# A change to a kernel

A Trainium2 kernel in raw Bass. Each change is traced through the code before it is run; then its result is given, and at the end why.

## The inputs

From the reference program:

~~~python
kernel_name = 'mk_hybrid_d1_jaxref_r4_156df9'
~~~

The reference program's inputs, by name, type and shape:

~~~text
L0_attn_a_x: float32 [2, 2048, 256]
L0_attn_a_Wq: float32 [16, 256, 16]
L0_attn_a_Wk: float32 [16, 256, 16]
L0_attn_a_Wv: float32 [16, 256, 16]
L0_attn_b_in_proj_w: float32 [8, 1024, 256]
L0_attn_b_conv_w: float32 [8, 512, 1, 4]
L0_attn_b_conv_b: float32 [8, 512]
L0_attn_b_out_proj_w: float32 [8, 256, 512]
L0_attn_b_router_w1: float32 [128, 256]
L0_attn_b_router_w2: float32 [8, 128]
L0_ffn_weight: float32 [256, 256]
~~~

## The kernel

This version passes the check below. Parts that the changes do not touch are left out, as marked.

~~~python
from contextlib import ExitStack
import numpy as np
import concourse.bass as bass
from concourse import mybir
F32 = mybir.dt.float32
F32R = mybir.dt.float32r
BF16 = mybir.dt.bfloat16
ALU = mybir.AluOpType
ACT = mybir.ActivationFunctionType
AX = mybir.AxisListType
P = 128
BATCH, SEQ, EMB = 2, 2048, 256
TOK = BATCH * SEQ
TILES = TOK // P
SBLK = TOK // 512
KC = EMB // P
HEADS, DH = 16, 16
GRP = 4
NGRP = HEADS // GRP
QBLK = SEQ // 512
KTILES = SEQ // P
EXPERTS, INNER, TAPS, RH = 8, 512, 4, 128
CCH = INNER // P
EPS = 1e-5
SCORE_SCALE = float(DH) ** -0.5
NEG = -1e30
SPLIT_Q = (0, 0, 0, 1, 1, 2)
SPLIT_K = (0, 1, 2, 0, 1, 0)
QK_ROWS = DH * len(SPLIT_Q)
MAX_ROWS = 3 * GRP
S_ROWS = QK_ROWS + MAX_ROWS
class Chain:
    def __init__(self, eng, sem, base=0):
        self.eng, self.sem, self.base, self.n = eng, sem, base, 0
    def __call__(self, ins):
        ins.then_inc(self.sem, 1)
        self.n += 1
        self.eng.wait_ge(self.sem, self.base + self.n)
def pipeline(eng, step):
    with eng.Fori(0, SBLK // 2 - 2) as h:
        for j in range(2):
            step(h * 2 + j, j, 3)
# ... lines 43 to 62 stand in the diff
    def hi(self, i, j):
        return self.xt_hi[:, j] if self.outputs is None else self.outputs[0][:, :, bass.ds(i * 512, 512)]
# ... lines 65 to 115 stand in the diff
        for c in range(KC):
            for t in range(4):
                ins = pe.transpose(self.ps_t[:, c, t * P:(t + 1) * P], self.xn[:, j, t, c * P:(c + 1) * P],
                                   self.env["ident"][:])
        ins.then_inc(self.transposed_s, 1)
    def high(self, act, i, j):
        act.wait_ge(self.transposed_s, i + 1 + 2)
        if self.used is not None:
            act.wait_ge(self.used, (i + 1) * self.per)
        act.activation(self.hi(i, j), self.ps_t[:], ACT.Copy).then_inc(self.high_done_s, 1)
    def low(self, dve, i, j):
        dve.wait_ge(self.high_done_s, i + 1)
        dve.tensor_tensor(self.lo(i, j), self.ps_t[:], self.hi(i, j).bitcast(F32), ALU.subtract)\
           .then_inc(self.low_done_s, 1)
    def wait_parts(self, pe, i):
        pe.wait_ge(self.low_done_s, i + 1 + 1)
def load_qk(sp, env, qk_parts, b, g):
    for t, (buf, split) in enumerate(((env["q"][b], SPLIT_Q), (env["k"][b], SPLIT_K))):
        for r, p in enumerate(split):
            src = qk_parts[t, p, bass.ts(g, GRP * DH), b * SEQ:(b + 1) * SEQ]
            sp.dma_start(buf[DH * r:DH * (r + 1)], src.rearrange("(j d) t -> d j t", d=DH))\
              .then_inc(env["qk_loaded"][b], 16)
def phase_project(nc, env, consts, x, wq_t, wk_t, wv_t, wf_t, qk_parts):
    with ExitStack() as ctx:
        def sb(name, shape, dt=F32):
            return ctx.enter_context(nc.sbuf_tensor("pj_" + name, shape, dt))
        def ps(name, shape):
            return ctx.enter_context(nc.psum_tensor("pj_" + name, shape, F32))
        def sem(name):
            return env["sem"]("pj_" + name)
        res, v_all = env["res"], env["v_all"]
        part = sb("part", [P, 2, 4, 3, 512], BF16)
        w_raw = sb("w_raw", [P, 3, KC, EMB])
        w_hi = sb("w_hi", [P, 3, KC, EMB], F32R)
        w_lo = sb("w_lo", [P, 3, KC, EMB], F32R)
        rest = sb("rest", [P, 4, 512])
        ps_p = ps("ps_p", [P, 6, 512])
# ... lines 153 to 159 stand in the diff
            sem("projected"), sem("first"), sem("rest"), sem("mid"), sem("low"))
        norm = Norm(env, "pj_n", sb, ps, projected, 6)
        v_done, stored = sem("v_done"), env["stored"]
        f_loaded, f_summed, f_total, f_chain = sem("f_loaded"), sem("f_summed"), sem("f_total"), sem("f_chain")
        with nc.Block() as block:
            @block.sync
            def _(sp):
                for j in range(2):
# ... lines 168 to 174 stand in the diff
                load_x(1)
                for name, (src, _, _) in consts.items():
                    sp.dma_start(env[name][:], src).then_inc(env["const_loaded"], 16)
                for s in range(2, SBLK):
                    load_x(s)
                sp.dma_start(f_raw[:], wf_t.rearrange("(c p) n -> p c n", p=P)).then_inc(f_loaded, 16)
                def step(i, p, left):
                    for j in range(4):
                        dst = qk_parts[j // 2, :, (j % 2) * P:(j % 2 + 1) * P, bass.ds(i * 512, 512)]
                        sp.wait_ge(low_done, i * 4 + j + 1 + 4)
                        sp.dma_start(dst.rearrange("a p t -> p a t"), part[:, p, j]).then_inc(stored[p], 16)
                    if left == SBLK // 2 - 2:
                        for j in range(2):
                            sp.wait_ge(stored[j], (i + 1) * 32 + 64)
                        load_qk(sp, env, qk_parts, 0, 0)
                pipeline(sp, step)
            @block.scalar
            def _(act):
# ... lines 193 to 199 stand in the diff
                    act.wait_ge(stored[p], (i - p) * 32 + 64)
                    for j in range(4):
                        act.wait_ge(projected, i * 6 + j + 1 + 12)
                        act.activation(part[:, p, j, 0], ps_p[:, j], ACT.Copy).then_inc(first_done, 1)
                    for j in range(2):
                        act.wait_ge(projected, i * 6 + j + 5 + 12)
                        act.activation(v_all[:, bass.ds(i * 4 + 2 * j, 2), :, :].rearrange("p a h d -> p (a h d)"),
                                       ps_p[:, 4 + j], ACT.Copy).then_inc(v_done, 1)
                    for j in range(4):
                        act.wait_ge(rest_done, i * 4 + j + 1 + 4)
                        act.activation(part[:, p, j, 1], rest[:, j], ACT.Copy).then_inc(mid_done, 1)
                pipeline(act, step)
            @block.gpsimd
            def _(pool):
                pool.sem_inc(low_done, 4)
                norm.constants(pool)
                for i in range(3):
                    norm.root_of(pool, i, i % 2)
                def step(i, p, left):
                    if left > 2:
                        norm.root_of(pool, i + 3, 1 - p)
                    for j in range(4):
                        pool.wait_ge(mid_done, i * 4 + j + 1)
                        pool.tensor_tensor(part[:, p, j, 2], rest[:, j], part[:, p, j, 1], ALU.subtract)\
                            .then_inc(low_done, 1)
                pipeline(pool, step)
            @block.vector
# ... lines 227 to 237 stand in the diff
                    if left > 0:
                        norm.low(dve, i + 1, 1 - p)
                    for j in range(4):
                        dve.wait_ge(first_done, i * 4 + j + 1)
# ... lines 242 to 248 stand in the diff
                link(dve.tensor_reduce(absum[:], f_raw[:], AX.XY, ALU.add, apply_absolute_value=True))
                dve.tensor_copy(abcopy[:], absum[:]).then_inc(f_summed, 1)
                dve.wait_ge(f_total, 1)
                link(dve.tensor_scalar(scale[:], norm.ps_t[:, 0, 0:1], 1.0 / (EMB * EMB), EPS, ALU.mult, ALU.max))
                link(dve.tensor_scalar(half[:], scale[:], 0.5, None, ALU.mult))
                link(dve.tensor_scalar(nhalf[:], scale[:], -0.5, None, ALU.mult))
                link(dve.tensor_scalar(below[:], f_raw[:], nhalf[:, 0:1], None, ALU.is_lt))
                dve.scalar_tensor_tensor(out=w_tern[:], in0=f_raw[:], scalar=half[:, 0:1], in1=below[:],
                                         op0=ALU.is_gt, op1=ALU.subtract)
            @block.tensor
            def _(pe):
                pe.sem_inc(norm.transposed_s, 2)
                pe.sem_inc(norm.low_done_s, 1)
                pe.sem_inc(projected, 12)
                pe.wait_ge(loaded_c, env["const_dmas"] * 16)
                norm.turn(pe, 0, 0)
                pe.wait_ge(w_lo_done, 1)
                def step(i, p, left):
                    if left > 0:
                        norm.turn(pe, i + 1, 1 - p)
                    norm.wait_parts(pe, i)
                    hi, lo = norm.xt_hi[:, p], norm.xt_lo[:, p]
                    for j in range(4):
# ... lines 272 to 280 left out
                    for j in range(2):
                        pe.wait_ge(v_done, i * 2 + j + 1)
                        for t in range(2):
                            n = 0
                            tok = slice((2 * j + t) * P, (2 * j + t + 1) * P)
                            for c in range(KC):
                                for a, b in ((hi, w_hi), (lo, w_hi), (hi, w_lo)):
                                    ins = pe.matmul(ps_p[:, 4 + j, t * EMB:(t + 1) * EMB], a[:, c, tok], b[:, 2, c],
# ... lines 289 to 292 left out
                pe.wait_ge(norm.low_done_s, SBLK + 1)
# ... lines 294 to 323 left out
def attention_order():
# ... lines 325 to 333 left out
    for x, (b, q, u) in enumerate(tiles):
        mine = ahead[x]
        cut = 1
        order += [("score", b, q, u, 0), ("score", b, q, u, 1)] + mine[:cut]
        if x:
            order.append(("value",) + tiles[x - 1])
# ... lines 340 to 346 left out
        if turn:
            order.append(("add",) + tiles[x - 2][:2])
    order += [("value",) + tiles[-1], ("copy",) + tiles[-1][:2], ("turn",) + tiles[-1][:2], ("add",) + tiles[-1][:2]]
    return order
def phase_attention(nc, env, qk_parts, max_rows):
    with ExitStack() as ctx:
        def sb(name, shape, dt=F32):
            return ctx.enter_context(nc.sbuf_tensor("at_" + name, shape, dt))
        sem = env["sem"]
        ident, identb, mask_q, mask_k = env["ident"], env["identb"], env["mask_q"], env["mask_k"]
        res, v_all = env["res"], env["v_all"]
# ... lines 358 to 367 left out
        zero = sb("zero", [P, 4, GRP])
# ... lines 369 to 377 left out
        n_score, n_value, n_block = kinds.count("score"), kinds.count("value"), BATCH * QBLK
# ... lines 379 to 397 left out
        with nc.Block() as block:
            @block.sync
            def _(sp):
                for j in range(2):
                    sp.wait_ge(env["stored"][j], (SBLK // 2 + 1) * 64)
# ... lines 403 to 413 left out
            def _(pool):
                for b in range(BATCH):
                    pool.memset(vb[b][:, :, :, DH:], 1.0).then_inc(v_ones, 1)
                pool.memset(zero[:], 0.0).then_inc(v_ones, 1)
# ... lines 418 to 422 left out
                def cut_max(n):
                    link = Chain(pool, lift_chain, n * 3)
                    pool.wait_ge(negated, n + 1)
                    link(pool.tensor_tensor(nm3[:, :, 0], nm[:], zero[:], ALU.add))
                    link(pool.tensor_tensor(nm_r[:], nm[:], nm3[:, :, 0], ALU.subtract))
                    link(pool.tensor_tensor(nm3[:, :, 1], nm_r[:], zero[:], ALU.add))
                    pool.tensor_tensor(nm3[:, :, 2], nm_r[:], nm3[:, :, 1], ALU.subtract).then_inc(nm_ready, 1)
# ... lines 430 to 434 left out
                with pool.Fori(0, NGRP) as g:
                    n_lift = v = 0
                    for step in order:
# ... lines 438 to 441 left out
                        elif kind == "value":
                            t, odd = divmod(v % (n_value // BATCH), 2)
                            if t < KTILES and odd:
# ... lines 445 to 451 left out
            def _(pe):
# ... lines 453 to 473 left out
                pe.sem_inc(exped, 2)
# ... lines 475 to 485 left out
                with pe.Fori(0, NGRP) as g:
                    s = k = v = n_lift = n_turn = 0
                    for step in order:
# ... lines 489 to 508 left out
                        elif kind == "value":
# ... lines 510 to 535 left out
            def _(act):
                with act.Fori(0, NGRP) as g:
                    s = n = k = 0
                    turn_slot = 0
                    for step in order:
                        kind, b, q = step[:3]
                        if kind == "score":
# ... lines 543 to 548 left out
                            act.activation(probs[:, unit % 2, h, 0:width], ps_s[:, s % S_BANKS, 0:width], ACT.Exp,
                                           scale=SCORE_SCALE).then_inc(exped, 1)
# ... lines 551 to 561 left out
            def _(dve):
                def max_step(step, slot, made):
                    _, b, q, qt, pair, ch = step
                    dve.wait_ge(slot_made, made + 1)
# ... lines 566 to 568 left out
                def negate(q, made):
                    dve.wait_ge(slot_read, made)
                    dve.tensor_reduce(nm[:], mx[:, q % 2, :, :, 0:q + 1], AX.X, ALU.max, negate=True)\
                       .then_inc(negated, 1)
                def fetch(slot, n, made):
                    dve.wait_ge(slot_made, made + 1)
                    dve.wait_ge(placed, n + 1)
                    dve.tensor_copy(lift_row[QK_ROWS:S_ROWS, :], slot_b[slot][QK_ROWS:S_ROWS, :]).then_inc(slot_read, 1)
                def place(b, q, made):
                    dve.wait_ge(slot_read, made)
# ... lines 579 to 581 left out
                dve.sem_inc(placed, 1)
# ... lines 583 to 596 left out
                with dve.Fori(0, NGRP) as g:
                    k = n_lift = n_turn = through = 0
                    for step in order:
                        kind, b, q = step[:3]
                        made = g * n_slot + n_pro + k
                        tile0 = b * KTILES + q * 4
                        if kind == "max":
                            max_step(step, k % 2, made)
                        elif kind == "negate":
                            negate(q, made)
                        elif kind == "lift":
                            fetch(k % 2, g * n_block + pro_lifts + n_lift, made)
# ... lines 609 to 612 left out
                        elif kind == "turn":
                            dve.wait_ge(slot_made, made + 1)
                            link = Chain(dve, turn_chain, g * n_block + n_turn)
                            o = ps_m[:, k % 2, 0].rearrange("p (t h d) -> p t h d", t=4, h=GRP)
                            link(dve.reciprocal(rden[:], o[:, :, :, DH]))
                            dve.tensor_tensor(gain[:], o[:, :, :, 0:DH],
                                              rden[:].unsqueeze(3).to_broadcast([P, 4, GRP, DH]), ALU.mult)\
                               .then_inc(slot_read, 1)
                            through = k + 1
                            n_turn += 1
                        elif kind == "add":
                            dve.wait_ge(slot_read, g * n_slot + n_pro + through)
                            r = res[:, tile0:tile0 + 4, bass.ts(g, GRP * DH)]
                            dve.tensor_tensor(r, r, gain[:].rearrange("p t h d -> p t (h d)"), ALU.add).then_inc(added, 1)
                        k += kind in SLOT_KINDS
def transposed_block(res, s):
    return res[:, bass.ts(s, 4), :].rearrange("p t d -> p (t d)").rearrange("p (c q) -> p c q", c=KC)
def phase_ffn(nc, env, name, untranspose, out=None):
    with ExitStack() as ctx:
        def sb(n, shape, dt=F32):
            return ctx.enter_context(nc.sbuf_tensor(f"{name}_{n}", shape, dt))
        def ps(n, shape):
            return ctx.enter_context(nc.psum_tensor(f"{name}_{n}", shape, F32))
        def sem(n):
            return env["sem"](f"{name}_{n}")
        ident, res, w_tern, scale = env["ident"], env["res"], env["w_tern"], env["scale"]
        ps_f = ps("ps_f", [P, 4, EMB])
# ... lines 640 to 646 stand in the diff
                if out is not None:
                    ov = out.rearrange("b (n p) d -> p (b n) d", p=P)
                    with sp.Fori(0, SBLK) as s:
                        sp.wait_ge(added, s + 1 + 1)
                        sp.dma_start(ov[:, bass.ts(s, 4), :], res[:, bass.ts(s, 4), :]).then_inc(stored, 16)
                    sp.wait_ge(stored, SBLK * 16)
            @block.scalar
            def _(act):
                if untranspose:
# ... lines 656 to 663 stand in the diff
            @block.gpsimd
            def _(pool):
                norm.constants(pool)
                for i in range(3):
                    norm.root_of(pool, i, i % 2)
                def step(i, p, left):
                    if left > 2:
                        norm.root_of(pool, i + 3, 1 - p)
                pipeline(pool, step)
            @block.vector
            def _(dve):
                dve.sem_inc(added, 1)
                def ready(i):
                    if untranspose:
                        dve.wait_ge(joined, i + 1)
                norm.begin(dve, ready)
# ... lines 680 to 689 stand in the diff
                    r = res[:, bass.ds(i * 4, 4), :]
                    dve.scalar_tensor_tensor(out=r, in0=ps_f[:], scalar=scale[:, 0:1], in1=r,
                                             op0=ALU.mult, op1=ALU.add).then_inc(added, 1)
                pipeline(dve, step)
            @block.tensor
            def _(pe):
                pe.sem_inc(norm.transposed_s, 2)
                pe.sem_inc(norm.low_done_s, 1)
                pe.sem_inc(made, 2)
                if untranspose:
                    for s in range(SBLK):
                        if s > 1:
                            pe.wait_ge(joined, s - 1)
                        for t in range(4):
                            for c in range(KC):
                                ins = pe.transpose(ps_a[:, s % 2, t, c * P:(c + 1) * P],
                                                   transposed_block(res, s)[:, c, t * P:(t + 1) * P], ident[:])
                        ins.then_inc(turned, 1)
                norm.turn(pe, 0, 0)
                def step(i, p, left):
                    if left > 0:
                        norm.turn(pe, i + 1, 1 - p)
                    norm.wait_parts(pe, i)
                    pe.wait_ge(added, i + 1)
                    for t in range(4):
                        n = 0
                        for c in range(KC):
                            for a in (norm.xt_hi, norm.xt_lo):
                                ins = pe.matmul(ps_f[:, t], a[:, p, c, t * P:(t + 1) * P], w_tern[:, c],
                                                start=(n == 0), stop=(n == 2 * KC - 1))
                                n += 1
                    ins.then_inc(made, 1)
                pipeline(pe, step)
WIN, WOUT = KC * 2 * INNER, CCH * EMB
PIECES = SBLK - 2
PIECE = (WIN + WOUT) // PIECES
def load_weights(sp, env, win_t, wout_t, e):
    w_raw = env["w_raw"]
    sp.dma_start(w_raw[:, 0:WIN].rearrange("p (c n) -> p c n", c=KC),
                 win_t[bass.ds(e, 1)].rearrange("a (c p) n -> p (a c) n", p=P)).then_inc(env["w_loaded"], 16)
    sp.dma_start(w_raw[:, WIN:].rearrange("p (c n) -> p c n", c=CCH),
                 wout_t[bass.ds(e, 1)].rearrange("a (c p) n -> p (a c) n", p=P)).then_inc(env["w_loaded"], 16)
def phase_router(nc, env, w1_t, w2_t, win_t, wout_t):
    with ExitStack() as ctx:
        def sb(n, shape, dt=F32):
            return ctx.enter_context(nc.sbuf_tensor("rt_" + n, shape, dt))
        def ps(n, shape):
            return ctx.enter_context(nc.psum_tensor("rt_" + n, shape, F32))
# ... lines 738 to 744 stand in the diff
        w2 = sb("w2", [P, EXPERTS])
        res_cur = sb("res_cur", [P, 2, 4, EMB])
        rh = sb("rh", [P, 2, 512])
        lg = sb("lg", [P, TILES, EXPERTS])
        ex = sb("ex", [P, TILES, EXPERTS])
        idx = sb("idx", [P, TILES, EXPERTS])
        cand = sb("cand", [P, TILES, EXPERTS])
        pick1 = sb("pick1", [P, TILES, EXPERTS])
        pick2 = sb("pick2", [P, TILES, EXPERTS])
        m1, m2 = sb("m1", [P, TILES]), sb("m2", [P, TILES])
        comb_tt = env["comb_tt"]
        ps_r = ps("ps_r", [P, 512])
        ps_l = ps("ps_l", [P, TILES, EXPERTS])
        ps_b = ps("ps_b", [P, KC, 512])
        ps_c = ps("ps_c", [P, 2, P])
        loaded, w1_hi_done, w1_lo_done = sem("loaded"), sem("w1_hi"), sem("w1_lo")
        hidden, silu_done, logit = sem("hidden"), sem("silu"), sem("logit")
        shifted, exp_done, comb_done, comb_turned, comb_copied = (
            sem("shifted"), sem("exp"), sem("comb"), sem("comb_turned"), sem("comb_copied"))
        moved, turned, kept = sem("moved"), sem("turned"), sem("kept")
        chain, idx_done = sem("chain"), sem("idx")
        with nc.Block() as block:
            @block.sync
# ... lines 768 to 770 left out
                load_weights(sp, env, win_t, wout_t, 0)
            @block.gpsimd
            def _(pool):
                pool.iota(idx[:], pattern=[[0, TILES], [1, EXPERTS]], base=0, channel_multiplier=0,
                          allow_small_or_imprecise_dtypes=True).then_inc(idx_done, 1)
                norm.constants(pool)
                for i in range(3):
                    norm.root_of(pool, i, i % 2)
                def step(i, p, left):
                    if left > 2:
                        norm.root_of(pool, i + 3, 1 - p)
                pipeline(pool, step)
                pool.wait_ge(env["w_hi_done"], PIECES)
                pool.tensor_tensor(env["w_lo"][:, 0], env["w_raw"][:], env["w_hi"][:, 0].bitcast(F32), ALU.subtract)\
                    .then_inc(env["w_lo_done"], PIECES)
            @block.scalar
            def _(act):
                act.sem_inc(silu_done, 1)
                act.sem_inc(kept, 1)
                act.wait_ge(loaded, 32)
                act.activation(w1_hi[:], w1_raw[:], ACT.Copy).then_inc(w1_hi_done, 1)
                def move(i, p):
                    src = res[:].rearrange("p t d -> p (t d)")[:, bass.ds(i * (4 * EMB), 4 * EMB)]
# ... lines 794 to 801 stand in the diff
                    act.wait_ge(logit, i + 1)
                    act.wait_ge(turned, i + 2)
                    act.activation(rh[:, p], ps_r[:], ACT.Silu).then_inc(silu_done, 1)
                    if left > 0:
                        move(i + 1, 1 - p)
                    act.wait_ge(turned, i + 1 + 2)
                    act.activation(transposed_block(res, i), ps_b[:], ACT.Copy).then_inc(kept, 1)
                pipeline(act, step)
                act.wait_ge(env["w_loaded"], 32)
                act.activation(env["w_hi"][:, 0], env["w_raw"][:], ACT.Copy).then_inc(env["w_hi_done"], PIECES)
                act.wait_ge(shifted, 1)
                act.activation(ex[:], cand[:], ACT.Exp).then_inc(exp_done, 1)
            @block.vector
            def _(dve):
                link = Chain(dve, chain)
                def ready(i):
                    if i == 2:
                        dve.wait_ge(w1_hi_done, 1)
                        dve.tensor_tensor(w1_lo[:], w1_raw[:], w1_hi[:].bitcast(F32), ALU.subtract)\
# ... lines 821 to 830 stand in the diff
                dve.wait_ge(logit, SBLK + 2)
                dve.wait_ge(idx_done, 1)
                def wide(a):
                    return a[:].unsqueeze(2).to_broadcast([P, TILES, EXPERTS])
                def pick(out, top):
                    link(dve.tensor_reduce(top[:], lg[:], AX.X, ALU.max))
                    link(dve.tensor_tensor(out[:], lg[:], wide(top), ALU.not_equal))
                    link(dve.scalar_tensor_tensor(out=out[:], in0=out[:], scalar=float(EXPERTS), in1=idx[:],
                                                  op0=ALU.mult, op1=ALU.add))
                    link(dve.tensor_reduce(m2[:], out[:], AX.X, ALU.min))
                    link(dve.tensor_tensor(out[:], out[:], wide(m2), ALU.is_equal))
                link(dve.tensor_copy(lg[:], ps_l[:]))
                link(dve.tensor_reduce(m1[:], lg[:], AX.X, ALU.max))
                dve.tensor_tensor(cand[:], lg[:], wide(m1), ALU.subtract).then_inc(shifted, 1)
                dve.wait_ge(shifted, 1)
                pick(pick1, m1)
                link(dve.scalar_tensor_tensor(out=lg[:], in0=pick1[:], scalar=NEG, in1=lg[:],
                                              op0=ALU.mult, op1=ALU.add))
                pick(pick2, m1)
                link(dve.tensor_tensor(pick1[:], pick1[:], pick2[:], ALU.add))
                dve.wait_ge(exp_done, 1)
                link(dve.tensor_tensor(ex[:], ex[:], pick1[:], ALU.mult))
                link(dve.tensor_reduce(m1[:], ex[:], AX.X, ALU.add))
                link(dve.reciprocal(m2[:], m1[:]))
                dve.tensor_tensor(ex[:], ex[:], wide(m2), ALU.mult).then_inc(comb_done, 1)
# ... lines 856 to 858 left out
            def _(pe):
                pe.sem_inc(norm.transposed_s, 2)
                pe.sem_inc(norm.low_done_s, 1)
                pe.sem_inc(logit, 2)
                pe.sem_inc(turned, 2)
                norm.turn(pe, 0, 0)
                pe.wait_ge(w1_lo_done, 1)
                def step(i, p, left):
                    if left > 0:
# ... lines 868 to 871 left out
                    for c in range(KC):
                        for a, b in ((w1_hi, ht_hi), (w1_hi, ht_lo), (w1_lo, ht_hi)):
# ... lines 874 to 891 left out
                for half in range(2):
                    ins = pe.transpose(ps_c[:, half], ex[:, half * 16:(half + 1) * 16, :]
                                       .rearrange("p a e -> p (a e)"), ident[:])
                ins.then_inc(comb_turned, 1)
def phase_mixture(nc, env, win_t, conv_w, conv_b, wout_t, comb_t, keep_hist):
    with ExitStack() as ctx:
        def sb(n, shape, dt=F32):
            return ctx.enter_context(nc.sbuf_tensor("mx_" + n, shape, dt))
        def ps(n, shape):
            return ctx.enter_context(nc.psum_tensor("mx_" + n, shape, F32))
        def sem(n):
            return env["sem"]("mx_" + n)
        res, ht_hi, ht_lo = env["res"], env["ht_hi"], env["ht_lo"]
# ... lines 905 to 909 left out
        keep = sb("keep", [P, SBLK])
# ... lines 911 to 918 left out
        ps_x, ps_z = ps("ps_x", [P, 2, 512]), ps("ps_z", [P, 2, 512])
        ps_o = ps("ps_o", [P, 2, KC, 512])
        def w_in(buf, par, c, col):
            at = c * 2 * INNER + col
            return buf[:, par, at:at + P]
        def w_out(buf, par, ch, half):
            at = WIN + ch * EMB + half * P
            return buf[:, par, at:at + P]
# ... lines 927 to 933 left out
        CH_E = SBLK * CCH
        def walk(eng):
            yield 0, 0, 0, 0, 0, None
            with eng.Fori(0, EXPERTS // 2) as pair:
                for par in range(2):
                    e = pair * 2 + par
                    if par:
                        yield 1, e, 0, 0, e * SBLK, 0
                    yield par, e, 1, 1, e * SBLK + 1, par
                    with eng.Fori(1, SBLK // 2) as half:
                        for j in range(2):
                            yield par, e, half * 2 + j, j, e * SBLK + half * 2 + j, par
                yield 0, e + 1, 0, 0, (e + 1) * SBLK, 1
        with nc.Block() as block:
            @block.sync
            def _(sp):
# ... lines 950 to 954 left out
                for half in range(2):
                    dst = comb_t[half * 16:(half + 1) * 16].rearrange("a e t -> (a e) t")
                    sp.dma_start(dst, env["comb_tt"][:, half]).then_inc(comb_stored, 16)
# ... lines 958 to 961 left out
                def load_comb(e, s, j):
                    sp.wait_ge(weighted, e * SBLK + s + 1)
# ... lines 964 to 966 left out
                def turn(pair, last):
                    for par in range(2):
                        e = pair * 2 + par
                        load_comb(e, 1, 1)
                        with sp.Fori(1, SBLK // 2) as half:
                            for j in range(2):
                                load_comb(e, half * 2 + j, j)
# ... lines 974 to 983 left out
            def _(pe):
                pe.sem_inc(o_made, ACT_BUFS)
                def gated_in(par, e, s, j, n, c):
# ... lines 987 to 990 left out
                    for out, made, freed, col in ((ps_x, x_made, x_copied, INNER), (ps_z, z_made, gated, 0)):
                        pe.wait_ge(freed, k + 1)
                        i = 0
                        for kc in range(KC):
                            hi, lo = (w_in(w, par, kc, col + c * P) for w in (w_hi, w_lo))
                            for a, b in ((hi, ht_hi), (hi, ht_lo), (lo, ht_hi)):
                                ins = pe.matmul(out[:, c % 2], a, b[:, kc, tok], start=(i == 0), stop=(i == 3 * KC - 1))
                                i += 1
                        ins.then_inc(made, 1)
                def project_out(par, j, n, c):
# ... lines 1001 to 1004 left out
                    for half in range(KC):
                        hi, lo = (w_out(w, par, c, half) for w in (w_hi, w_lo))
                        for i, (a, b) in enumerate(((hi, act_hi), (hi, act_lo), (lo, act_hi))):
                            ins = pe.matmul(ps_o[:, j, half], a, b[:, c], start=(c == 0 and i == 0),
# ... lines 1009 to 1017 left out
                for half in range(KC):
                    pe.matmul(ps_o[:, 0, half], w_out(w_hi, 0, 0, half), act_hi[:, 0], start=False, stop=True)
            @block.scalar
            def _(act):
                act.sem_inc(x_copied, 2)
                act.sem_inc(gated, 2)
                act.sem_inc(silu_done, 2)
# ... lines 1025 to 1058 left out
            def _(dve):
                dve.sem_inc(hist_done, CCH)
                dve.sem_inc(mul_done, 2)
                dve.sem_inc(weighted, 2)
# ... lines 1063 to 1066 left out
                def convolve(e, s, j, n, c):
# ... lines 1068 to 1074 left out
                    bias = cb[:, bass.ds(e, 1), c:c + 1].rearrange("p a c -> p (a c)")
                    dve.tensor_scalar(out, xin[:, c, 0:512], w(0), bias, ALU.mult, ALU.add).then_inc(tap, 1)
                    for i in range(1, TAPS):
                        dve.wait_ge(tap, k * TAPS + i)
                        dve.scalar_tensor_tensor(out=out, in0=xin[:, c, i:i + 512], scalar=w(i), in1=out,
                                                 op0=ALU.mult, op1=ALU.add).then_inc(tap, 1)
                    dve.tensor_scalar(xin[:, c, 0:HIST], xin[:, c, 512:512 + HIST], keep[:, bass.ds(s, 1)], None,
                                      ALU.mult).then_inc(hist_done, 1)
                def multiply(n, c):
# ... lines 1084 to 1086 left out
                    dve.tensor_tensor(act_x[:, c % 2], act_x[:, c % 2], gate[:, c % 2], ALU.mult).then_inc(mul_done, 1)
                def weigh(j, n):
                    dve.wait_ge(o_made, (n + 1) * CCH + ACT_BUFS)
                    dve.wait_ge(added, n + 1)
                    dve.tensor_tensor(part[:], ps_o[:, j], comb[:, j].unsqueeze(1).to_broadcast([P, KC, 512]),
                                      ALU.mult).then_inc(weighted, 1)
# ... lines 1093 to 1103 left out
            def _(pool):
                pool.sem_inc(lo_done, 2)
                pool.sem_inc(added, 1)
                def low(n, c):
                    k = n * CCH + c
                    pool.wait_ge(hi_done, k + 1)
                    pool.tensor_tensor(act_lo[:, c], act_x[:, c % 2], act_hi[:, c].bitcast(F32), ALU.subtract)\
                        .then_inc(lo_done, 1)
                def accumulate(s, n):
                    pool.wait_ge(weighted, n + 1 + 2)
                    r = res[:, bass.ds(s * 4, 4), :].rearrange("p t d -> p (t d)")
                    pool.tensor_tensor(r, r, part[:].rearrange("p c q -> p (c q)"), ALU.add).then_inc(added, 1)
                for par, e, s, j, n, prev in walk(pool):
                    for c in range(CCH):
# ... lines 1118 to 1121 left out
                        if c == 2 and not isinstance(s, int):
                            at = bass.ds(s * PIECE - 2 * PIECE, PIECE)
                            pool.wait_ge(w_hi_done, (e + 1) * PIECES + s - 1)
                            pool.tensor_tensor(w_lo[:, 1 - par, at], w_raw[:, at], w_hi[:, 1 - par, at].bitcast(F32),
                                               ALU.subtract).then_inc(w_lo_done, 1)
                    if prev is not None:
                        if isinstance(s, int) and s == 0:
                            accumulate(SBLK - 1, n - 1)
                        else:
                            accumulate(s - 1, n - 1)
def transformer(nc, x, wq_t, wk_t, wv_t, win_t, conv_w, conv_b, wout_t, w1_t, w2_t, wf_t,
                identity, identity_b, mask_q, mask_k, max_rows, ones, keep_hist, out):
    qk_parts = nc.dram_tensor("qk_parts", [2, 3, EMB, TOK], BF16, kind="Internal").ap()
    comb_t = nc.dram_tensor("comb_t", [TILES, EXPERTS, P], F32, kind="Internal").ap()
    with ExitStack() as ctx:
        def keep(name, shape, dt=F32):
            return ctx.enter_context(nc.sbuf_tensor("sb_" + name, shape, dt))
        env = {"sem": lambda name: ctx.enter_context(nc.semaphore(name))}
        consts = {"ident": (identity, F32, P), "ones": (ones, F32, P), "identb": (identity_b, BF16, P),
                  "mask_q": (mask_q, BF16, P), "mask_k": (mask_k, BF16, P)}
        for name, (_, dt, n) in consts.items():
            env[name] = keep(name, [P, n], dt)
        env["res"] = keep("res", [P, TILES, EMB])
        env["const_loaded"], env["const_dmas"] = env["sem"]("const_loaded"), len(consts)
        env["w_tern"], env["scale"] = keep("w_tern", [P, KC, EMB], F32R), keep("scale", [P, 1])
        with ExitStack() as attention:
            env["v_all"] = attention.enter_context(nc.sbuf_tensor("v_all", [P, TILES, HEADS, DH], F32))
# ... lines 1149 to 1155 left out
        with ExitStack() as mixture:
            def for_mixture(name, shape, dt=F32):
                return mixture.enter_context(nc.sbuf_tensor(name, shape, dt))
            env["ht_hi"], env["ht_lo"] = (for_mixture(n, [P, KC, TOK], F32R) for n in ("ht_hi", "ht_lo"))
# ... lines 1160 to 1163 left out
                env[name] = env["sem"](name)
# ... lines 1165 to 1167 left out
def kernel(L0_attn_a_x, L0_attn_a_Wq, L0_attn_a_Wk, L0_attn_a_Wv, L0_attn_b_in_proj_w, L0_attn_b_conv_w,
# ... lines 1169 to 1172 left out
    def heads_out(w):
        return np.ascontiguousarray(np.asarray(w).transpose(1, 0, 2).reshape(EMB, HEADS * DH))
# ... lines 1175 to 1183 left out
    keep_hist = np.ones((P, SBLK), np.float32)
    keep_hist[:, SBLK // BATCH - 1::SBLK // BATCH] = 0.0
# ... lines 1186 to 1196 left out
    args = {n: nc.dram_tensor(n, a.shape, mybir.dt.from_np(a.dtype), kind="ExternalInput").ap() for n, a in arrays.items()}
    out = nc.dram_tensor("out", (BATCH, SEQ, EMB), F32, kind="ExternalOutput").ap()
    transformer(nc, **args, out=out)
    return run_bass_kernel_spmd(nc, [arrays], core_ids=[0]).results[0]["out"]
~~~

## The check

Each version is built for the chip and then run in the instruction-level simulator with its race detector on. The run must end, and the outputs must be finite and agree with the reference within bounds. A version can fail by a data race, a semaphore race, a deadlock, NaN or inf, wrong values, a read of memory that it has not written, or a refusal by the build. The simulator fills memory that was never written with NaN and refuses most reads of bytes that still belong to an earlier tile. The race detector takes semaphore waits and drains, with what follows from them, as order. Queue order serves between TensorE's matmuls and transposes, except in the row-tile case below; on another engine it does not order a compute instruction's write after an earlier compute instruction's read, whatever the distance. It also counts as data races, when nothing orders them, two engines on one PSUM bank and 32-partition quadrant, reads included; two matmuls from different row tiles of one tiling mode into one bank and quadrant; and two Pool instructions in which different Q7 cores both read or both write the same 16 partitions, the cores being counted from each operand's start partition. A wait on an engine's compute instruction covers its earlier compute instructions. Most reads of SBUF or PSUM bytes last written under another tensor's name are refused, padding included.

## Change 1, to the kernel above

~~~diff
--- before.py
+++ after.py
@@ -43,20 +43,22 @@
     for i in range(SBLK - 4, SBLK):
         step(i, i % 2, SBLK - 1 - i)
 class Norm:
-    def __init__(self, env, name, sb, ps, used=None, per=1, outputs=None):
+    def __init__(self, env, name, sb, ps, used=None, per=1, outputs=None, on_act=False):
         sem = env["sem"]
-        self.used, self.per = used, per
+        self.used, self.per, self.on_act = used, per, on_act
         self.env, self.res, self.outputs = env, env["res"], outputs
         self.stats = sb("stats", [P, 2, 4, 6])
-        self.mean, self.var, self.tmp = (sb(n, [P, 2, 4]) for n in ("mean", "var", "tmp"))
-        self.rstd, self.root, self.sq, self.scaled = (sb(n, [P, 2, 4]) for n in ("rstd", "root", "sq", "scaled"))
-        self.eps, self.nhalf, self.threehalf, self.power = (sb("n_" + n, [P, 4]) for n in ("eps", "nhalf", "threehalf", "power"))
+        self.mean, self.var, self.diff, self.shift = (sb(n, [P, 2, 4]) for n in ("mean", "var", "diff", "shift"))
+        self.rstd, self.root, self.sq, self.hv = (sb(n, [P, 2, 4]) for n in ("rstd", "root", "sq", "hv"))
+        self.values = {"eps": EPS, "half": 0.5, "quarter": 0.25, "per_emb": 1.0 / EMB, "minus_half": -0.5,
+                       "three_halves": 1.5, "zero": 0.0}
+        self.const = {n: sb("n_" + n, [P, 4]) for n in self.values}
         self.xn = sb("xn", [P, 2, 4, EMB])
         if outputs is None:
             self.xt_hi = sb("xt_hi", [P, 2, KC, 512], F32R)
             self.xt_lo = sb("xt_lo", [P, 2, KC, 512], F32R)
         self.ps_t = ps("ps_t", [P, KC, 512])
-        self.var_chain_s, self.var_ready_s = sem(name + "_var_chain"), sem(name + "_var_ready")
+        self.measured_s = sem(name + "_measured")
         self.root_chain_s, self.root_done_s = sem(name + "_root_chain"), sem(name + "_root_done")
         self.normed_s, self.transposed_s = sem(name + "_normed"), sem(name + "_transposed")
         self.high_done_s, self.low_done_s, self.set_s = sem(name + "_high"), sem(name + "_low"), sem(name + "_set")
@@ -65,51 +67,65 @@
     def lo(self, i, j):
         return self.xt_lo[:, j] if self.outputs is None else self.outputs[1][:, :, bass.ds(i * 512, 512)]
     def constants(self, pool):
-        for buf, value in ((self.eps, EPS), (self.nhalf, -0.5), (self.threehalf, 1.5), (self.power, -0.5)):
-            pool.memset(buf[:], value).then_inc(self.set_s, 1)
-        pool.wait_ge(self.set_s, 4)
+        for name, value in self.values.items():
+            pool.memset(self.const[name][:], value).then_inc(self.set_s, 1)
+        pool.wait_ge(self.set_s, len(self.values))
+    def measure(self, dve, i, j):
+        for t in range(4):
+            ins = dve.bn_stats(self.stats[:, j, t], self.res[:, i * 4 + t, :])
+        ins.then_inc(self.measured_s, 1)
     def root_of(self, pool, i, j):
-        link = Chain(pool, self.root_chain_s, i * 6)
-        y, sq, sc = self.root[:, j], self.sq[:, j], self.scaled[:, j]
-        pool.wait_ge(self.var_ready_s, i + 1)
-        link(pool.tensor_tensor(sc, self.var[:, j], self.eps[:], ALU.add))
-        link(pool.tensor_tensor(y, sc, self.power[:], ALU.pow))
+        link = Chain(pool, self.root_chain_s, i * 9)
+        c, st = self.const, self.stats[:, j]
+        mean, var, diff, y, sq, hv = (b[:, j] for b in (self.mean, self.var, self.diff, self.root, self.sq, self.hv))
+        rstd, shift = self.rstd[:, j], self.shift[:, j]
+        pool.wait_ge(self.measured_s, i + 1)
+        pool.tensor_tensor(mean, st[:, :, 1], st[:, :, 4], ALU.add)
+        pool.tensor_tensor(diff, st[:, :, 1], st[:, :, 4], ALU.subtract)
+        link(pool.tensor_tensor(var, st[:, :, 2], st[:, :, 5], ALU.add))
+        pool.tensor_tensor(mean, mean, c["half"][:], ALU.mult)
+        pool.tensor_tensor(diff, diff, diff, ALU.mult)
+        link(pool.tensor_tensor(var, var, c["per_emb"][:], ALU.mult))
+        pool.tensor_tensor(diff, diff, c["quarter"][:], ALU.mult)
+        link(pool.tensor_tensor(var, var, c["eps"][:], ALU.add))
+        link(pool.tensor_tensor(var, var, diff, ALU.add))
+        pool.tensor_tensor(hv, var, c["minus_half"][:], ALU.mult)
+        link(pool.tensor_tensor(y, var, c["minus_half"][:], ALU.pow))
         link(pool.tensor_tensor(sq, y, y, ALU.mult))
-        link(pool.tensor_tensor(sq, sq, sc, ALU.mult))
-        link(pool.tensor_tensor(sq, sq, self.nhalf[:], ALU.mult))
-        link(pool.tensor_tensor(sq, sq, self.threehalf[:], ALU.add))
-        pool.tensor_tensor(self.rstd[:, j], y, sq, ALU.mult).then_inc(self.root_done_s, 1)
-    def norm(self, dve, i, j):
-        link = Chain(dve, self.var_chain_s, i * 6)
-        st = self.stats[:, j]
+        link(pool.tensor_tensor(sq, sq, hv, ALU.mult))
+        link(pool.tensor_tensor(sq, sq, c["three_halves"][:], ALU.add))
+        if not self.on_act:
+            pool.tensor_tensor(rstd, y, sq, ALU.mult).then_inc(self.root_done_s, 1)
+            return
+        pool.tensor_tensor(shift, c["zero"][:], mean, ALU.subtract)
+        link(pool.tensor_tensor(rstd, y, sq, ALU.mult))
+        pool.tensor_tensor(shift, shift, rstd, ALU.mult).then_inc(self.root_done_s, 1)
+    def apply(self, eng, i, j):
+        eng.wait_ge(self.root_done_s, i + 1)
+        eng.wait_ge(self.transposed_s, i + 1)
         for t in range(4):
-            ins = dve.bn_stats(st[:, t], self.res[:, i * 4 + t, :])
-        link(ins)
-        even, odd = st[:, :, 1], st[:, :, 4]
-        mean, var, tmp = self.mean[:, j], self.var[:, j], self.tmp[:, j]
-        link(dve.tensor_tensor(mean, even, odd, ALU.add))
-        link(dve.tensor_scalar(mean, mean, 0.5, None, ALU.mult))
-        link(dve.tensor_tensor(tmp, even, odd, ALU.subtract))
-        link(dve.scalar_tensor_tensor(out=tmp, in0=tmp, scalar=0.25, in1=tmp, op0=ALU.mult, op1=ALU.mult))
-        link(dve.tensor_tensor(var, st[:, :, 2], st[:, :, 5], ALU.add))
-        dve.scalar_tensor_tensor(out=var, in0=var, scalar=1.0 / EMB, in1=tmp, op0=ALU.mult, op1=ALU.add)\
-           .then_inc(self.var_ready_s, 1)
-    def apply(self, dve, i, j):
-        dve.wait_ge(self.root_done_s, i + 1)
-        dve.wait_ge(self.transposed_s, i + 1)
-        for t in range(4):
-            ins = dve.tensor_scalar(self.xn[:, j, t], self.res[:, i * 4 + t, :], self.mean[:, j, t:t + 1],
-                                    self.rstd[:, j, t:t + 1], ALU.subtract, ALU.mult)
+            out, x, rstd = self.xn[:, j, t], self.res[:, i * 4 + t, :], self.rstd[:, j, t:t + 1]
+            if self.on_act:
+                ins = eng.activation(out, x, ACT.Identity, bias=self.shift[:, j, t:t + 1], scale=rstd)
+            else:
+                ins = eng.tensor_scalar(out, x, self.mean[:, j, t:t + 1], rstd, ALU.subtract, ALU.mult)
         ins.then_inc(self.normed_s, 1)
     def begin(self, dve, ready):
         for i in range(2):
             ready(i)
-            self.norm(dve, i, i)
-        self.apply(dve, 0, 0)
+            self.measure(dve, i, i)
+        if not self.on_act:
+            self.apply(dve, 0, 0)
         ready(2)
-        self.norm(dve, 2, 0)
-        self.apply(dve, 1, 1)
+        self.measure(dve, 2, 0)
+        if not self.on_act:
+            self.apply(dve, 1, 1)
         self.low(dve, 0, 0)
+    def begin_act(self, act):
+        if self.on_act:
+            self.apply(act, 0, 0)
+            self.apply(act, 1, 1)
+        self.high(act, 0, 0)
     def turn(self, pe, i, j):
         pe.wait_ge(self.normed_s, i + 1)
         pe.wait_ge(self.low_done_s, i + 1)
@@ -153,7 +169,7 @@
         f_raw, below = sb("f_raw", [P, KC, EMB]), sb("below", [P, KC, EMB])
         absum, abcopy, half, nhalf = (sb(n, [P, 1]) for n in ("absum", "abcopy", "half", "neg_half"))
         w_tern, scale = env["w_tern"], env["scale"]
-        loaded_x = [sem("loaded_x0"), sem("loaded_x1"), sem("loaded_x_rest")]
+        loaded_x = [sem(f"loaded_x{n}") for n in ("0", "1", "2", "_rest")]
         loaded_w, loaded_c = sem("loaded_w"), env["const_loaded"]
         w_hi_done, w_lo_done = sem("w_hi"), sem("w_lo")
         projected, first_done, rest_done, mid_done, low_done = (
@@ -168,7 +184,7 @@
                     sp.sem_inc(stored[j], 64)
                 xv = x.rearrange("b (n p) d -> p (b n) d", p=P)
                 def load_x(s):
-                    sp.dma_start(res[:, 4 * s:4 * s + 4, :], xv[:, 4 * s:4 * s + 4, :]).then_inc(loaded_x[min(s, 2)], 16)
+                    sp.dma_start(res[:, 4 * s:4 * s + 4, :], xv[:, 4 * s:4 * s + 4, :]).then_inc(loaded_x[min(s, 3)], 16)
                 load_x(0)
                 for s, w in enumerate((wq_t, wk_t, wv_t)):
                     sp.dma_start(w_raw[:, s], w.rearrange("(c p) n -> p c n", p=P)).then_inc(loaded_w, 16)
@@ -193,7 +209,7 @@
                 act.sem_inc(v_done, 2)
                 act.wait_ge(loaded_w, 48)
                 act.activation(w_hi[:], w_raw[:], ACT.Copy).then_inc(w_hi_done, 1)
-                norm.high(act, 0, 0)
+                norm.begin_act(act)
                 def step(i, p, left):
                     if left > 0:
                         norm.high(act, i + 1, 1 - p)
@@ -227,11 +243,12 @@
             def _(dve):
                 dve.sem_inc(rest_done, 4)
                 def ready(i):
-                    dve.wait_ge(loaded_x[i], 16 if i < 2 else 16 * (SBLK - 2))
+                    dve.wait_ge(loaded_x[i], 16)
                     if i == 2:
                         dve.wait_ge(w_hi_done, 1)
                         dve.tensor_tensor(w_lo[:], w_raw[:], w_hi[:].bitcast(F32), ALU.subtract).then_inc(w_lo_done, 1)
                 norm.begin(dve, ready)
+                dve.wait_ge(loaded_x[3], 16 * (SBLK - 3))
                 def step(i, p, left):
                     if left > 1:
                         norm.apply(dve, i + 2, p)
@@ -242,7 +259,7 @@
                         dve.wait_ge(low_done, i * 4 + j + 1)
                         dve.tensor_tensor(rest[:, j], ps_p[:, j], part[:, p, j, 0], ALU.subtract).then_inc(rest_done, 1)
                         if j == 1 and left > 2:
-                            norm.norm(dve, i + 3, 1 - p)
+                            norm.measure(dve, i + 3, 1 - p)
                 pipeline(dve, step)
                 link = Chain(dve, f_chain)
                 dve.wait_ge(f_loaded, 16)
@@ -640,7 +657,7 @@
         ps_a = ps("ps_a", [P, 2, 4, EMB])
         made, added = sem("made"), sem("added")
         turned, joined, stored = sem("turned"), sem("joined"), sem("stored")
-        norm = Norm(env, name + "_n", sb, ps, made)
+        norm = Norm(env, name + "_n", sb, ps, made, on_act=True)
         with nc.Block() as block:
             @block.sync
             def _(sp):
@@ -656,8 +673,10 @@
                     for s in range(SBLK):
                         act.wait_ge(turned, s + 1)
                         act.activation(res[:, 4 * s:4 * s + 4, :], ps_a[:, s % 2], ACT.Copy).then_inc(joined, 1)
-                norm.high(act, 0, 0)
+                norm.begin_act(act)
                 def step(i, p, left):
+                    if left > 1:
+                        norm.apply(act, i + 2, p)
                     if left > 0:
                         norm.high(act, i + 1, 1 - p)
                 pipeline(act, step)
@@ -680,10 +699,8 @@
                 if untranspose:
                     dve.wait_ge(joined, SBLK)
                 def step(i, p, left):
-                    if left > 1:
-                        norm.apply(dve, i + 2, p)
                     if left > 2:
-                        norm.norm(dve, i + 3, 1 - p)
+                        norm.measure(dve, i + 3, 1 - p)
                     if left > 0:
                         norm.low(dve, i + 1, 1 - p)
                     dve.wait_ge(made, i + 1 + 2)
@@ -738,7 +755,7 @@
         def sem(n):
             return env["sem"]("rt_" + n)
         ident, res, ht_hi, ht_lo = env["ident"], env["res"], env["ht_hi"], env["ht_lo"]
-        norm = Norm(env, "rt_n", sb, ps, outputs=(ht_hi, ht_lo))
+        norm = Norm(env, "rt_n", sb, ps, outputs=(ht_hi, ht_lo), on_act=True)
         w1_raw = sb("w1_raw", [P, KC, RH])
         w1_hi = sb("w1_hi", [P, KC, RH], F32R)
         w1_lo = sb("w1_lo", [P, KC, RH], F32R)
@@ -794,8 +811,10 @@
                     act.activation(res_cur[:, p].rearrange("p t d -> p (t d)"), src, ACT.Copy).then_inc(moved, 1)
                 act.wait_ge(turned, 2)
                 move(0, 0)
-                norm.high(act, 0, 0)
+                norm.begin_act(act)
                 def step(i, p, left):
+                    if left > 1:
+                        norm.apply(act, i + 2, p)
                     if left > 0:
                         norm.high(act, i + 1, 1 - p)
                     act.wait_ge(hidden, i + 1)
@@ -821,10 +840,8 @@
                             .then_inc(w1_lo_done, 1)
                 norm.begin(dve, ready)
                 def step(i, p, left):
-                    if left > 1:
-                        norm.apply(dve, i + 2, p)
                     if left > 2:
-                        norm.norm(dve, i + 3, 1 - p)
+                        norm.measure(dve, i + 3, 1 - p)
                     if left > 0:
                         norm.low(dve, i + 1, 1 - p)
                 pipeline(dve, step)
~~~

### Trace

1. The hunks in order.
- `Norm.__init__` gains `on_act=False`. It drops `tmp`, `scaled`, `var_chain_s` and `var_ready_s`. It adds `diff`, `shift`, `hv`, seven `[P, 4]` constants and `measured_s`.
- `constants` does seven memsets and waits `len(self.values)`.
- `norm` becomes `measure`, which runs only bn_stats.
- `root_of` now does the mean and variance arithmetic on Pool, and its chain base goes from `i * 6` to `i * 9`.
- `apply` takes either engine, and `begin` and `begin_act` split the prologue.
- Project: `loaded_x` has four semaphores and `load_x` uses `min(s, 3)`. Scalar calls `begin_act`. `ready` waits 16, with one wait on `loaded_x[3]` after `begin`. `measure` replaces `norm` in the step.
- FFN and router: `on_act=True`, with `apply` moved from the vector step to the scalar step.

2. Space and operands. Against four old constants there are seven of 16 bytes per partition, plus small `[P, 2, 4]` buffers (`tmp` and `scaled` out; `diff`, `shift`, `hv` in). Growth is tens of bytes, so no sum is needed. Each Norm now needs one semaphore fewer. All new Pool operands are SBUF tiles starting at partition 0, so no PSUM reaches Pool and the core split is the same for every operand. The Identity activation takes `[P, 1]` bias and scale pointers, a form the Trainium skill gives for ScalarE (activation LUTs page). Nothing here is refused.

3. Constants. Are all seven written before use? `self.set_s` gets seven increments of 1 and `pool.wait_ge(self.set_s, len(self.values))` waits 7. Every buffer in `self.const` comes from `self.values`. All are written under the right name before `root_of`.

4. Loads in project. `load_x(0)`, `load_x(1)` and `load_x(2)` each give 16 to their own semaphore. s = 3..7 gives 5 × 16 = 80 on the fourth. SBLK = 4096 / 512 = 8, so `16 * (SBLK - 3)` = 80. The wait stands before the step that measures tile block 3, so these counts agree.

5. Does `measure` publish all four statistics? Its increment is on the last bn_stats, and a wait on it covers the earlier three. `pool.wait_ge(self.measured_s, i + 1)` for i = 0 needs 1. DVE supplies 1 at i = 0 and 2 at i = 1, with no dependence on Pool in between. The Pool read of `st` for i = 0 and 1 is ordered.

6. Data order inside `root_of`. `mean` and `diff` are issued unlinked, then `link(... var ...)` follows. The wait on var's increment covers the two earlier instructions, so `mean * half`, `diff * diff` and `var * per_emb` read landed bytes. The second link covers `diff * diff` before `diff * quarter`. The third covers the quarter product before `var + diff`. The fourth precedes both `hv` and `y`. The fifth covers `hv` before `sq * hv`. The arithmetic is y·(1.5 − 0.5·var·y²), as before. Within one call, with the chain working, no data is unordered.

7. Chain count, the second half of `root_of`. `Chain(pool, self.root_chain_s, i * 9)` requires each earlier call to have made 9 increments. The links, counted by hand:
- 1 var = st2 + st5
- 2 var · per_emb
- 3 var + eps
- 4 var + diff
- 5 y = pow
- 6 sq = y·y
- 7 sq · hv
- 8 sq + three_halves
- 9 `link(pool.tensor_tensor(rstd, y, sq, ALU.mult))`, only after `if not self.on_act:` has not returned.

With `on_act=True` there are 9, matching the base. With `on_act=False` the branch issues rstd with `.then_inc(self.root_done_s, 1)` and returns, so only 8 increments reach `root_chain_s`.

8. Which Norm takes the short branch? `norm = Norm(env, "pj_n", sb, ps, projected, 6)` passes used and per only, so `on_act` is False. Its Pool block runs `for i in range(3): norm.root_of(pool, i, i % 2)`.
- i = 0: base 0, waits 1 to 8, each met by its own increment. The semaphore ends at 8, and `root_done_s` becomes 1.
- i = 1: base 9. `measured_s` is 2, so it passes. The first link raises the semaphore from 8 to 9, and `self.eng.wait_ge(self.sem, self.base + self.n)` asks for 9 + 1 = 10.

Could another place add the missing 1? The Norm class is printed whole across the hunks and the context, and `root_chain_s` appears only in `__init__` and `root_of`. The final rstd increments `root_done_s` instead. The old code had 6 links against `i * 6`, which matched, so no prior offset makes up for it. Pool stops at this wait for ever.

9. What follows on the other engines. DVE `begin` passes `apply(0, 0)` (root_done 1, and `transposed_s` pre-raised by 2), then measures block 2. It stops in `apply(1, 1)` at `eng.wait_ge(self.root_done_s, 2)`. Scalar waits in `high(act, 0, 0)` for `transposed_s` 3, which PE can supply after `normed_s` 1. PE goes on to the first step, where `norm.turn(pe, 1, 1)` waits `normed_s` 2, which never comes. The program cannot leave the project phase.

10. Races before that point. `measure(2, 0)` overwrites `stats[:, 0]`, which Pool read for i = 0. In project, DVE has passed `root_done_s` ≥ 1 by then, and that increment on Pool's last instruction covers the reads. `rstd[:, 0]` and `mean[:, 0]` would be rewritten only by `root_of` 2, which is never reached. Nothing races in the reachable part.

11. The later phases, briefly. With `on_act=True`, `begin` does `measure(2, 0)` with no `apply` on DVE before it. No printed wait puts Pool's read of `stats[:, 0]` for i = 0 ahead of that rewrite. This is a possible data race in the FFN and router, but execution must first leave project.

12. Weighing. The chain miscount in project is certain on every schedule and is met at the second `root_of`. The unguarded statistics rewrite lies in phases behind it. The forecast is a hang, with Pool waiting for 10 on a semaphore that holds 9.

Verdict before the run: it deadlocks (chance of passing: 2 in 100).

### Result

The version deadlocked.

~~~text
DeadlockException: Deadlock detected!
simulate(): machine quiescent with 17 timeline(s) still parked — deadlock:
  core 0 I-1051: parked on SemWait { wait: SyncWait { sync_type: semaphore, id: 120, ant_name: Some("pj_n_normed"), wait_mode: sem_ge_reg, wait_value: None, wait_reg: Some("PE_tmp_1048") }, receive_overhead_ns: 12 }
  core 0 I-14025: parked on SemWait { wait: SyncWait { sync_type: semaphore, id: 116, ant_name: Some("pj_low"), wait_mode: sem_ge_reg, wait_value: None, wait_reg: Some("SP_tmp_80") }, receive_overhead_ns: 0 }
  core 0 I-14035: parked on SemWait { wait: SyncWait { sync_type: semaphore, id: 121, ant_name: Some("pj_n_transposed"), wait_mode: sem_ge_reg, wait_value: None, wait_reg: Some("Activation_tmp_211") }, receive_overhead_ns: 4 }
  core 0 I-488: parked on SemWait { wait: SyncWait { sync_type: semaphore, id: 118, ant_name: Some("pj_n_root_chain"), wait_mode: sem_ge_imm, wait_value: Some(10), wait_reg: None }, receive_overhead_ns: 35 }
[cut]
~~~

## Trying a fix

Steps 7 and 8 found it: `pj_n_root_chain` is the semaphore parked at 10. The base must match each branch's links. Step 11's prologue slip is mended too: with `on_act=True`, `apply(act, 0, 0)` must finish before `measure(dve, 2, 0)`, which also frees `rstd` and `shift` for `root_of` 2.

~~~diff
--- before.py
+++ after.py
@@ -76,5 +76,5 @@
         ins.then_inc(self.measured_s, 1)
     def root_of(self, pool, i, j):
-        link = Chain(pool, self.root_chain_s, i * 9)
+        link = Chain(pool, self.root_chain_s, i * (9 if self.on_act else 8))
         c, st = self.const, self.stats[:, j]
         mean, var, diff, y, sq, hv = (b[:, j] for b in (self.mean, self.var, self.diff, self.root, self.sq, self.hv))
@@ -118,4 +118,6 @@
             self.apply(dve, 0, 0)
         ready(2)
+        if self.on_act:
+            dve.wait_ge(self.normed_s, 1)
         self.measure(dve, 2, 0)
         if not self.on_act:
~~~

The base becomes 8 per call in project and 9 elsewhere. The new wait needs only the first Scalar apply, which rests on statistics already published, so it closes no cycle. It covers Pool's first reads and Scalar's reads of slot 0. In later steps `low` waits on `high_done_s`, after Scalar's next apply. The main risk is an ordering fault in left-out lines or a refusal of the Identity form, neither reached before the hang. Chance of passing: 86 in 100.

The patched version passed the check.

The run confirms both hunks together; the chain base is cured. The `normed_s` wait was not tested alone, so its need rests on the code, and the patched version was not run on a chip. "must finish before `measure(dve, 2, 0)`" is too strong: `stats` needs only `root_done_s` at 1 there, and Pool could wait for `normed_s` in `root_of` 2. The overlap of that measure with Scalar's first `apply` is given up. The risk named above of a build that refuses the Identity form was already out: each version is built before it is run, and the first version ran until it hung.

## Why change 1 failed

A wait on a running count is met only if the earlier calls together add at least what the base assumes; if they add more, it can pass too early. The rule comes from the code of `Chain`. Before the change `root_of` had one path, with six links against `i * 6`.

A chip would hang too (not run): the wait is in the program and its increment does not exist. The hang page of the Trainium skill lists unsatisfiable semaphore waits as a cause.

The second hunk rests on another rule: a buffer may be rewritten only when the write is ordered after every earlier read of it, here by a wait. The old `begin` had `self.apply(dve, 0, 0)` on the vector engine between the first and third statistics. Its wait for `root_done_s` covered Pool's reads, and its place ahead of the third block's increment covered its own. Moving it to Scalar removed both.

The trace in hindsight. The forecast was right. Steps 7 and 8 decided it. The result settles the doubt whether anything supplies the missing increment.

Step 11 named a second possible fault, which no run showed: `measure(2, 0)` can overwrite `stats[:, 0]` before Pool reads it. It stopped short of its twin: with `on_act=True`, `root_of` 2 can rewrite `rstd[:, 0]` and `shift[:, 0]` before Scalar's `apply(0, 0)` reads them. The patched version has neither: `dve.wait_ge(self.normed_s, 1)` orders both in the prologue.

To carry over. When a helper that bases a running semaphore count on a fixed number per call gains a branch with an early return, count the increments on each branch against that number, and test the second call. When work moves to another engine, look for the buffers that its old place protected.
